# A change to a kernel

A Trainium2 kernel in Tile for eight cores. Each change is traced through the code before it is run; then its result is given, and at the end why.

## The inputs

From the reference program:

~~~python
kernel_name = 'mk_prb_d1_jaxref_r4_0bb327'
_drawn_inputs = setup_float32
def setup_float32(seed: int=0):
    np.random.seed(seed)
    _w = jnp.asarray
    def _L0_attn_setup():
        import jax, jax.numpy as jnp
        import numpy as np
        H = 16
        SEG = 512
        DIL = 8
        BLOCK_M = 64
        key = jax.random.key(0)
        k1, k2, k3 = jax.random.split(key, 3)
        B, M, D = (2, 2048, 256)
        x = jax.random.normal(k1, (B, M, D), dtype=jnp.float32)
        Wqkv = jax.random.normal(k2, (3 * D, D), dtype=jnp.float32) * 0.02
        Wout = jax.random.normal(k3, (D, D), dtype=jnp.float32) * 0.02
        return {'x': x, 'Wqkv': Wqkv, 'Wout': Wout}
    _L0_attn_in = _L0_attn_setup()
    def _L0_ffn_setup():
        import jax, jax.numpy as jnp
        import numpy as np
        HIDDEN = 256
        INTER = 1024
        key = jax.random.key(0)
        k1, k2, k3, k4, k5 = jax.random.split(key, 5)
        hidden_states = jax.random.normal(k1, (4, 512, HIDDEN), dtype=jnp.float32)
        W1 = jax.random.normal(k2, (HIDDEN, INTER), dtype=jnp.float32) * (1.0 / np.sqrt(HIDDEN))
        b1 = jax.random.normal(k3, (INTER,), dtype=jnp.float32) * 0.02
        W2 = jax.random.normal(k4, (INTER, HIDDEN), dtype=jnp.float32) * (1.0 / np.sqrt(INTER))
        b2 = jax.random.normal(k5, (HIDDEN,), dtype=jnp.float32) * 0.02
        return {'hidden_states': hidden_states, 'W1': W1, 'b1': b1, 'W2': W2, 'b2': b2}
    _L0_ffn_in = _L0_ffn_setup()
    _d = {'L0_attn_x': _L0_attn_in['x'], 'L0_attn_Wqkv': _L0_attn_in['Wqkv'], 'L0_attn_Wout': _L0_attn_in['Wout'], 'L0_ffn_W1': _L0_ffn_in['W1'], 'L0_ffn_b1': _L0_ffn_in['b1'], 'L0_ffn_W2': _L0_ffn_in['W2'], 'L0_ffn_b2': _L0_ffn_in['b2']}
    _x0 = _d['L0_attn_x']
    _d['L0_attn_x'] = jax.random.normal(jax.random.fold_in(jax.random.key(0), 1), (16, 1024, 256), dtype=_x0.dtype)
    del _x0
    return _d
def setup_float32(seed=0):
    import zlib
    import numpy as np
    out = dict(_drawn_inputs(seed))
    spreads = {}
    factors = {'L0_attn_Wqkv': 5.357, 'L0_attn_Wout': 5.332, 'L0_ffn_b1': 4.93, 'L0_ffn_b2': 3.541}
    for name, (base, spread) in spreads.items():
        noise = np.random.default_rng([zlib.crc32(name.encode()), seed]).standard_normal(out[name].shape)
        drawn = base * np.exp(spread * noise) if base else spread * noise
        out[name] = jnp.asarray(drawn.astype(out[name].dtype))
    for name, factor in factors.items():
        out[name] = (out[name] * factor).astype(out[name].dtype)
    return out
def setup_inputs():
    return {k: jnp.asarray(v).astype(jnp.bfloat16) for k, v in setup_float32(0).items()}
~~~

## The kernel

This version passes the check below.

~~~python
import numpy as np
import ml_dtypes
import concourse.bass as bass
import concourse.tile as tile
from concourse import mybir
from concourse.libnrt import ArmIdentity, get_dma_mask_from_physical
BF = mybir.dt.bfloat16
F32 = mybir.dt.float32
ACT = mybir.ActivationFunctionType
ALU = mybir.AluOpType
AX = mybir.AxisListType
NSEG = 4
NJ = 4
D = 256
INTER = 1024
PA = {ArmIdentity(k, n=128).logical: ArmIdentity(k, n=128).pa for k in range(128)}
ORDER = """
vbd:G warm:A bn_0_0:D bn_0_2:D rs_0_0:A wqt_0:P0 wqt_1:P1 xn_0_1:D rs_0_2:A xn_0_0:D wqe_1:A
xt_0_0:P2 xn_0_3:D xn_0_2:D wqe_0:A wqt_2:P3 bn_1_0:D xt_0_1:P1 xte_0_0:A b1t:P0 xte_0_1:A b1e:D
bn_1_2:D f1a_0_0:P2 wqe_2:A kk_0:P0 f1_0_6:P1 kke_0:A rs_1_0:G qq_0_1:P3 bn_2_0:D f1e_0_6:A
f1_0_0:P f1_0_2:P0 qqe_0_1:A f1_0_4:P1 f1e_0_0:A xn_1_3:G sc_0_1_0:P0 xn_1_1:D sc_0_1_1:P1
f1e_0_4:A f1_0_5:P3 xn_1_2:D xn_1_0:D f1e_0_2:A mx_0_1_0:D f1a_0_1:P2 rs_2_0:G xt_1:P1 f1e_0_5:A
qq_0_0:P0 xte_1:A mx_0_1_1:D rd_2_2:G f1_0_3:P3 f1_0_1:P xn_2_3:G qqe_0_0:A f1_1_1:P1 sb_0_1_0:D
f1e_0_1:A f1_1_5:P0 f1e_0_3:A xn_2_2:G f1_1_0:P2 sb_0_1_1:D f1e_1_1:A kk_1:P3 sc_0_0_1:P0
kke_1:A xn_2_1:G f1e_1_5:A f1_1_6:P1 bn_3_0:D f1e_1_0:A f1_1_2:P3 f1_1_4:P0 f1e_1_6:A xn_2_0:G
f1e_1_2:A sc_0_0_0:P1 f1e_1_4:D vv_0:P2 ex_0_1_0:A kb_1:G mx_0_0_1:D xt_2:P1 rd_2_1:G qq_1_0:P3
vve_0:A rs_3_0:G xte_2:A f1_1_7:P0 mx_0_0_0:D qq_1_1:P2 qqe_1_0:A f1_2_3:P1 sb_0_0_1:D xn_3_1:G
qqe_1_1:A qq_2_1:P3 f1e_2_3:A qq_2_0:P2 sb_0_0_0:D f1e_1_7:A xk_2:G sc_1_1_1:P0 qqe_2_0:A
kk_2:P1 xn_3_2:G vv_2:P0 qqe_2_1:A mx_1_1_1:D sc_1_1_0:P1 kke_2:A vve_2:A wot:P2 xn_3_3:G
ex_0_1_1:A f1_2_0:P3 mx_1_1_0:D f1_0_7:P1 woe:A f2_0_0_0:P0 rd_1_0:G sb_1_1_1:D f1e_0_7:A
f2_0_1_0:P kb_2:G ex_0_0_1:A f1_2_6:P2 xn_3_0:G sb_1_1_0:D f1_1_3:P1 f1e_2_0:A f2_0_1_1:P
f1e_2_6:A rd_1_1:G f1e_1_3:D sc_2_1_1:P0 sc_2_1_0:P1 ex_0_0_0:A xt_3:P3 rd_2_0:G mx_2_1_1:D
rd_3_3:G ad_0_1:P2 xte_3:A f1_2_5:P1 mx_2_1_0:D xk_1:G f2_0_0_1:P ln_0_1:A rd_3_2:G ad_0_0:P3
f1e_2_5:A sb_2_1_1:D f1_2_4:P2 rd_0_0:G ln_0_0:A an_0_0:P1 rd_2_3:G f1e_2_4:A sb_2_1_0:D
qq_3_1:P3 rd_1_3:G re_0_0:A f1_3_4:P2 rd_3_0:G qqe_3_1:A nm_0_0:D sc_1_0_1:P0 f1e_3_4:A xk_3:G
sc_1_0_0:P1 an_0_1:P3 mx_1_0_0:D re_0_1:A kk_3:P1 rd_0_3:G f2_0_2_0:P2 kke_3:A ex_1_1_1:A
f2_0_3_0:P rd_0_1:G mx_1_0_1:D f2_0_2_1:P kb_3:G ex_2_1_1:A f1_3_0:P1 rd_1_2:G nm_0_1:D
f2_0_3_1:P f1e_3_0:A rd_3_1:G sb_1_0_1:D op_0_1:P f1_2_2:P3 ex_1_1_0:A rd_0_2:G f1_3_1:P1
sb_1_0_0:D f1e_2_2:A op_0_0:P op_0_3:P op_0_2:P f1e_3_1:A fi_0_0:D vv_1:P3 ex_1_0_0:A
sc_2_0_0:P0 fi_0_1:D sc_2_0_1:P1 f2_1_0_0:P1 mx_2_0_0:D vve_1:A f2_1_0_1:P ex_1_0_1:A f1_2_1:P0
mx_2_0_1:D ad_1_1:P2 f1e_2_1:A ad_1_0:P3 f2_1_1_0:P ln_1_0:A sb_2_0_0:D qq_3_0:P0 re_1_0:A
f2_1_1_1:P ln_1_1:A sb_2_0_1:D an_1_0:P3 qqe_3_0:A f1_3_7:P2 re_1_1:A nm_1_0:D an_1_1:P0
f1e_3_7:A sc_3_1_1:P0 nm_1_1:D sc_3_1_0:P1 ex_2_0_0:A f2_1_2_0:P3 mx_3_1_0:D op_1_0:P f2_1_2_1:P
ex_2_1_0:A op_1_1:P mx_3_1_1:D f1_2_7:P2 ex_2_0_1:A f2_1_3_0:P fi_1_0:D f2_1_3_1:P f1e_2_7:A
sb_3_1_0:D ad_2_1:P0 ad_2_0:P1 an_2_1:P2 ln_2_0:A op_1_2:P sb_3_1_1:D op_1_3:P ln_2_1:A
f2_2_2_0:P1 re_2_1:A an_2_0:P0 fi_1_1:D sc_3_0_1:P1 re_2_0:A sc_3_0_0:P0 nm_2_1:D vv_3:P3
f2_2_2_1:P mx_3_0_0:D vve_3:A ex_3_1_0:A f1_3_2:P2 f2_2_0_0:P3 nm_2_0:D f1e_3_2:A f2_2_3_0:P
mx_3_0_1:D ex_3_1_1:A f2_2_3_1:P op_2_2:P f1_3_6:P0 sb_3_0_0:D op_2_3:P f1e_3_6:A ad_3_1:P2
fi_2_1:D f2_2_1_0:P ex_3_0_0:A op_2_1:P sb_3_0_1:D op_2_0:P f2_2_0_1:P ln_3_1:A f1_3_3:P0
ex_3_0_1:A f2_2_1_1:P f1e_3_3:D an_3_1:P1 re_3_1:A fi_2_0:D ad_3_0:P2 f1_3_5:P0 ln_3_0:A
nm_3_1:D an_3_0:P3 f1e_3_5:D re_3_0:A f2_3_2_0:P0 nm_3_0:D f2_3_2_1:P op_3_2:P f2_3_1_0:P2
fi_3_2:D f2_3_1_1:P op_3_1:P f2_3_3_0:P1 fi_3_1:D op_3_3:P f2_3_3_1:P f2_3_0_0:P1 fi_3_3:D
f2_3_0_1:P op_3_0:P fi_3_0:D
"""
PE_SUB = []
WARM = 7
F1_HALVES = [(0, 0), (0, 1)]
SPLIT = 2
STORES = """
own_0_0 own_0_1 own_0_2 own_0_3 recv_0 recv_1 recv_2 recv_3 own_1_0 own_1_1 recv_4 own_1_2
own_1_3 recv_5 recv_6 recv_7 own_2_2 own_2_3 recv_8 recv_9 own_2_0 own_2_1 recv_10 recv_11
own_3_2 own_3_1 recv_12 own_3_3 recv_13 own_3_0 recv_14 recv_15 recv_16
"""
PO_POOLS = "spsp"
def input_shard_spec():
    return {"L0_attn_x": (("core_a", "core_b", "hbm"), None, None)}
def kernel(tc, ins, outs):
    nc = tc.nc
    x, Wqkv, Wout = ins["L0_attn_x"], ins["L0_attn_Wqkv"], ins["L0_attn_Wout"]
    W1, b1, W2, b2 = ins["L0_ffn_W1"], ins["L0_ffn_b1"], ins["L0_ffn_W2"], ins["L0_ffn_b2"]
    out = outs[0]
    xv = x.rearrange("b t d -> (b t) d").rearrange("(s j p) d -> s p j d", s=NSEG, j=NJ, p=128)
    ov = out.rearrange("b t d -> (b t) d").rearrange(
        "(r s j p) d -> s j p r d", r=8, s=NSEG, j=NJ, p=128)
    ident_d = nc.inline_tensor(np.eye(128, dtype=ml_dtypes.bfloat16), name="ident_c")
    p = np.arange(128)
    mask_np = np.stack([((p // 16) % 2 == 0), ((p // 16) % 2 == 1)], axis=1).astype(np.float32)
    mask_d = nc.inline_tensor(mask_np, name="mask_c")
    with (
        tc.sbuf_pool(name="const", bufs=1) as cp,
        tc.sbuf_pool(name="persist", bufs=1) as pp,
        tc.sbuf_pool(name="work", bufs=2) as wp,
        tc.psum_pool(name="ps_sc", bufs=1) as ps_sc,
        tc.psum_pool(name="ps_p", bufs=1) as ps_p,
    ):
        xs = [pp.tile([128, NJ, D], BF, name=f"x{s}") for s in range(NSEG)]
        ident = cp.tile([128, 128], BF, name="ident")
        mask = cp.tile([128, 2], F32, name="mask")
        wqkv_raw = cp.tile([128, 6, D], BF, name="wqkv_raw")
        wout_raw = cp.tile([128, 2, D], BF, name="wout_raw")
        w1 = cp.tile([128, 2, INTER], BF, name="w1")
        w2 = cp.tile([128, 8, D], BF, name="w2")
        b1r = cp.tile([8, 128], BF, name="b1r")
        b2b = cp.tile([128, D], BF, name="b2b")
        wqkv_v = Wqkv.rearrange("(c p) d -> p c d", p=128)
        nc.sync.dma_start(out=xs[0][:, 0:2], in_=xv[0][:, 0:2])
        nc.scalar.dma_start(out=xs[0][:, 2:4], in_=xv[0][:, 2:4])
        nc.sync.dma_start(out=wqkv_raw[:, 0:2], in_=wqkv_v[:, 0:2])
        nc.scalar.dma_start(out=ident[:], in_=ident_d[:, :])
        for e in (2, 4):
            nc.sync.dma_start(out=wqkv_raw[:, e:e + 2], in_=wqkv_v[:, e:e + 2])
        nc.sync.dma_start(out=xs[1][:], in_=xv[1])
        nc.sync.dma_start(out=b1r[:], in_=b1.rearrange("(c p) -> c p", p=128))
        nc.sync.dma_start(out=mask[:], in_=mask_d[:, :])
        w1_v = W1.rearrange("(c p) i -> p c i", p=128)
        for i in (0, 512):
            nc.sync.dma_start(out=w1[:, :, i:i + 512], in_=w1_v[:, :, i:i + 512])
        nc.sync.dma_start(out=xs[2][:], in_=xv[2])
        nc.sync.dma_start(out=xs[3][:], in_=xv[3])
        nc.sync.dma_start(out=wout_raw[:], in_=Wout.rearrange("(c p) d -> p c d", p=128))
        nc.sync.dma_start(out=w2[:], in_=W2.rearrange("(c p) d -> p c d", p=128))
        nc.sync.dma_start(out=b2b[:], in_=b2[:].partition_broadcast(128))
        vbd = pp.tile([128, NSEG, 8, 32], BF, name="vbd")
        wqkvT = cp.tile([128, 2, 3 * D], BF, name="wqkvT")
        woutT = cp.tile([128, 2, D], BF, name="woutT")
        b1T = cp.tile([128, 8], F32, name="b1T")
        rx = pp.tile([128, NSEG, 7, NJ, D], BF, name="rx")
        def per_seg(pool, shape, dt, name):
            return [pool.tile(shape, dt, name=f"{name}{s}") for s in range(NSEG)]
        sts = per_seg(pp, [128, NJ, 6], F32, "st")
        mvs = per_seg(pp, [128, NJ, 2], F32, "mv")
        lnvs = per_seg(pp, [128, NJ], F32, "lnv")
        rstds = per_seg(pp, [128, NJ], F32, "rstd")
        xns = per_seg(pp, [128, NJ, D], BF, "xn")
        xnTs = per_seg(pp, [128, 2, 512], BF, "xnT")
        qTs = per_seg(pp, [128, 2, 512], BF, "qT")
        kbds = per_seg(pp, [128, 2, 2, 64], BF, "kbd")
        xbs = per_seg(pp, [128, NJ, D], F32, "xb")
        hTs = per_seg(pp, [128, 8, 512], BF, "hT")
        atTs = qTs
        ofs = xns
        live = {}
        czs = [pp.tile([128, 4, 32], BF, name=f"cz{k}") for k in range(2)] if PE_SUB else []
        wz = xns[NSEG - 1][:].rearrange("p a b -> p (a b)")[:, 0:512]
        mhalf = cp.tile([128, NJ], F32, name="mhalf")
        eps_ln = cp.tile([128, 1], F32, name="eps_ln")
        eps_den = cp.tile([128, 1], F32, name="eps_den")
        onesbd = cp.tile([128, 32], BF, name="onesbd")
        ws = per_seg(pp, [128, 8, 512], BF, "w")
        sds = [pp.tile([128, 1024], BF, name=f"sd{k}") for k in range(4 if PE_SUB else 5)]
        sds.append(wqkv_raw[:].rearrange("p a b -> p (a b)")[:, 0:1024])
        free_sd = list(range(len(sds)))
        def wtile(s):
            return ws[s]
        E = mybir.EngineType
        by_letter = {"P": nc.tensor, "A": nc.scalar, "D": nc.vector, "G": nc.gpsimd}
        banks = [ps_p.tile([128, 512], F32, name=f"p{k}") for k in range(4)]
        scs = [ps_sc.tile([128, 2, 512], F32, name=f"sc{k}") for k in range(2)]
        slot = [0]
        def bank(shape, dt):
            t = banks[slot[0]][:] if dt is F32 else banks[slot[0]][:].bitcast(dt)
            t = t[:, 0:int(np.prod(shape[1:]))]
            return t if len(shape) == 2 else t.rearrange("p (a b) -> p a b", a=shape[1])
        def copy(eng, dst, src):
            (nc.scalar.copy if eng is nc.scalar else nc.vector.tensor_copy)(dst, src)
        def xk(s, dc):
            return xnTs[s][:, dc].rearrange("p (k e) -> p k e", e=8)[:, :, 0]
        def u_warm(eng):
            nc.scalar.preload_act_table_set("natural_log_exp_and_others")
        def u_vbd(eng):
            nc.gpsimd.memset(vbd[:], 0.0)
            nc.gpsimd.memset(onesbd[:], 0.0)
            nc.gpsimd.memset(onesbd[0:64, 0:16], 1.0)
            nc.gpsimd.memset(onesbd[64:128, 16:32], 1.0)
            if PE_SUB:
                for cz in czs:
                    nc.gpsimd.memset(cz[:], 0.0)
        def u_wqt(eng, part):
            e0, e1 = ((0, 2), (2, 4), (4, 6))[part]
            pt = live["wq", part] = bank([128, 2, (e1 - e0) * 128], BF)
            for dc in range(2):
                for ec in range(e0, e1):
                    nc.tensor.transpose(pt[:, dc, (ec - e0) * 128:(ec - e0 + 1) * 128],
                                        wqkv_raw[:, ec, dc * 128:(dc + 1) * 128], ident[:])
        def u_wqe(eng, part):
            e0, e1 = ((0, 2), (2, 4), (4, 6))[part]
            copy(eng, wqkvT[:, :, e0 * 128:e1 * 128], live["wq", part][:])
        def u_b1t(eng):
            live["b1"] = bank([128, 8], BF)
            nc.tensor.transpose(live["b1"][:], b1r[:], ident[0:8, 0:8])
        def u_b1e(eng):
            copy(eng, b1T[:], live["b1"][:])
        def u_wot(eng):
            pt = live["wo"] = bank([128, 2, D], BF)
            for dc in range(2):
                for ec in range(2):
                    nc.tensor.transpose(pt[:, dc, ec * 128:(ec + 1) * 128],
                                        wout_raw[:, ec, dc * 128:(dc + 1) * 128], ident[:])
        def u_woe(eng):
            copy(eng, woutT[:], live["wo"][:])
        def u_bn(eng, s, a):
            b = a + 2 if s < 2 else NJ
            for j in range(a, b):
                nc.vector.bn_stats(sts[s][:, j, :], xs[s][:, j, :])
            for j in range(a, b):
                nc.vector.bn_aggr(mvs[s][:, j, :], sts[s][:, j, :])
        def u_rs(eng, s, a):
            b = a + 2 if s == 0 else NJ
            if eng is nc.scalar:
                nc.scalar.activation(lnvs[s][:, a:b], mvs[s][:, a:b, 1], ACT.Ln, bias=eps_ln[:])
                nc.scalar.activation(rstds[s][:, a:b], lnvs[s][:, a:b], ACT.Exp, scale=-0.5)
            else:
                nc.gpsimd.tensor_scalar(lnvs[s][:, a:b], mvs[s][:, a:b, 1], 1e-5, None, ALU.add)
                nc.gpsimd.tensor_tensor(rstds[s][:, a:b], lnvs[s][:, a:b], mhalf[:, a:b], ALU.pow)
        def u_xn(eng, s, j):
            eng.tensor_scalar(xns[s][:, j, :], xs[s][:, j, :], mvs[s][:, j, 0:1],
                              rstds[s][:, j:j + 1], ALU.subtract, ALU.mult)
        def u_rd(eng, s, j):
            nc.gpsimd.tensor_tensor(xbs[s][:, j, :], xs[s][:, j, :], b2b[:], ALU.add)
        def u_xt(eng, s, h=None):
            j0, j1 = (0, NJ) if h is None else (2 * h, 2 * h + 2)
            pt = live["xt", s, h] = bank([128, 2, (j1 - j0) * 128], BF)
            for j in range(j0, j1):
                for dc in range(2):
                    nc.tensor.transpose(pt[:, dc, (j - j0) * 128:(j - j0 + 1) * 128],
                                        xns[s][:, j, dc * 128:(dc + 1) * 128], ident[:])
        def u_xte(eng, s, h=None):
            dst = xnTs[s][:] if h is None else xnTs[s][:, :, h * 256:(h + 1) * 256]
            copy(eng, dst, live["xt", s, h][:])
        def u_kk(eng, s):
            pk = live["kk", s] = bank([128, 2, 64], F32)
            for c in range(2):
                for dc in range(2):
                    nc.tensor.matmul(pk[:, c, :], wqkvT[:, dc, D + c * 128:D + (c + 1) * 128],
                                     xk(s, dc), start=(dc == 0), stop=(dc == 1))
        def u_kke(eng, s):
            pk = live["kk", s]
            if s > 0:
                kr = live["kr", s] = wp.tile([128, 2, 64], BF, name="kr")
                copy(eng, kr[:], pk[:])
                return
            for h2 in range(2):
                if eng is nc.scalar:
                    eng.activation(kbds[s][:, :, h2, :], pk[:], ACT.Copy, scale=mask[:, h2:h2 + 1])
                else:
                    eng.tensor_scalar(kbds[s][:, :, h2, :], pk[:], mask[:, h2:h2 + 1], None, ALU.mult)
        def u_kb(eng, s):
            nc.gpsimd.tensor_tensor(kbds[s][:], live["kr", s][:].unsqueeze(2).broadcast_to([128, 2, 2, 64]),
                                    mask[:].unsqueeze(1).unsqueeze(3).broadcast_to([128, 2, 2, 64]), ALU.mult)
        def u_qq(eng, s, c):
            pq = live["qq", s, c] = bank([128, 512], F32)
            for dc in range(2):
                nc.tensor.matmul(pq[:], wqkvT[:, dc, c * 128:(c + 1) * 128], xnTs[s][:, dc, :],
                                 start=(dc == 0), stop=(dc == 1))
        def u_qqe(eng, s, c):
            copy(eng, qTs[s][:, c, :], live["qq", s, c][:])
        def u_xk(eng, s):
            live["xk", s] = wp.tile([128, 2, 128], BF, name="xk")
            for h2 in range(2):
                eng.tensor_copy(live["xk", s][:, :, 64 * h2:64 * h2 + 64],
                                xnTs[s][:].rearrange("p c (k e) -> p c k e", e=8)[:, :, :, 0])
        def u_vv(eng, s):
            pv = live["vv", s] = bank([128, 8, 32], F32)
            for dc in range(2):
                if s > 0:
                    nc.tensor.matmul(pv[:].rearrange("p a b -> p (a b)"), live["xk", s][:, dc, :],
                                     wqkvT[:, dc, 2 * D:3 * D], start=(dc == 0), stop=(dc == 1))
                    continue
                for h2 in range(2):
                    nc.tensor.matmul(pv[64 * h2:64 * h2 + 64].rearrange("p a b -> p (a b)"), xk(s, dc),
                                     wqkvT[:, dc, 2 * D:3 * D], start=(dc == 0), stop=(dc == 1))
        def u_vve(eng, s):
            pv = live["vv", s]
            copy(eng, vbd[0:64, s, :, 0:16], pv[0:64, :, 0:16])
            copy(eng, vbd[64:128, s, :, 16:32], pv[64:128, :, 16:32])
        def blocks(sc):
            return sc[:].rearrange("p h (n m) -> p (h n) m", m=64)
        def u_sc(eng, s, c, h):
            sc = live["sc", s, c, h] = scs[slot[0]]
            for k in range(2):
                rows = slice(64 * h + 32 * k, 64 * h + 32 * k + 32)
                nc.tensor.matmul(sc[:, k, :], kbds[s][rows, c].rearrange("p a b -> p (a b)"),
                                 qTs[s][rows, c, :], start=True, stop=(s, c, h) not in PE_SUB)
        def u_mx(eng, s, c, h):
            if (s, c, h) in PE_SUB:
                cm = live["mx", s, c, h] = czs[PE_SUB.index((s, c, h)) % 2]
                dst = cm[:, 2 * h:2 * h + 2, 0:8]
                src = live["sc", s, c, h][:].rearrange("p h (n m) -> p h n m", m=64)
            else:
                cm = live["mx", s, c, h] = wp.tile([128, 16], F32, name="cm", bufs=4)
                dst, src = cm[:], blocks(live["sc", s, c, h])
            nc.vector.tensor_reduce(dst, src, AX.X, ALU.max)
        def u_ct(eng, s, c, h):
            pt = live["ct", s, c, h] = bank([128, 128], BF)
            nc.tensor.transpose(pt[:], live["mx", s, c, h][:].rearrange("p a b -> p (a b)"), ident[:])
        def u_cte(eng, s, c, h):
            cT = live["cT", s, c, h] = wp.tile([128, 128], BF, name="cT", bufs=2)
            rows = slice(64 * h, 64 * h + 64)
            copy(eng, cT[rows, :], live["ct", s, c, h][rows, :])
        def u_cs(eng, s, c, h):
            for k in range(2):
                rows = slice(64 * h + 32 * k, 64 * h + 32 * k + 32)
                nc.tensor.matmul(live["sc", s, c, h][:, k, :], live["cT", s, c, h][rows, :], ind[rows, :],
                                 start=False, stop=True)
        def u_sb(eng, s, c, h):
            live["sd", s, c, h] = free_sd.pop(0)
            sd = live["sb", s, c, h] = sds[live["sd", s, c, h]]
            nc.vector.tensor_tensor(sd[:, 0:1024].rearrange("p (n m) -> p n m", m=64), blocks(live["sc", s, c, h]),
                                    live["mx", s, c, h][:].unsqueeze(2).broadcast_to([128, 16, 64]),
                                    ALU.subtract)
        def u_ex(eng, s, c, h):
            g = c * 4 + 2 * h
            src = (live["sc", s, c, h][:].rearrange("p k m -> p (k m)") if (s, c, h) in PE_SUB
                   else live["sb", s, c, h][:, 0:1024])
            nc.scalar.activation(wtile(s)[:, g:g + 2, :].rearrange("p a b -> p (a b)"), src, ACT.Exp, scale=0.25)
            if (s, c, h) not in PE_SUB:
                free_sd.append(live["sd", s, c, h])
        def u_an(eng, s, c):
            pn = live["an", s, c] = bank([128, 512], F32)
            for k in range(4):
                nc.tensor.matmul(pn[32 * k:32 * k + 32, :], vbd[:, s, 4 * c + k, :], wtile(s)[:, 4 * c + k, :],
                                 start=True, stop=True)
        def u_ad(eng, s, c):
            pd = live["ad", s, c] = bank([128, 512], F32)
            for k in range(4):
                nc.tensor.matmul(pd[32 * k:32 * k + 32, :], onesbd[:], wtile(s)[:, 4 * c + k, :],
                                 start=True, stop=True)
        def u_ln(eng, s, c):
            rec = live["re", s, c] = wp.tile([128, 512], F32, name="rec", bufs=3)
            nc.scalar.activation(rec[:], live["ad", s, c][:], ACT.Ln, bias=eps_den[:])
        def u_re(eng, s, c):
            rec = live["re", s, c]
            nc.scalar.activation(rec[:], rec[:], ACT.Exp, scale=-1.0)
        def u_nm(eng, s, c):
            nc.vector.tensor_tensor(atTs[s][:, c, :], live["an", s, c][:], live["re", s, c][:], ALU.mult)
        def f1_part(s, i, cols):
            for dc in range(2):
                nc.tensor.matmul(live["f1", s, i][:, cols], w1[:, dc, i * 128:(i + 1) * 128], xnTs[s][:, dc, cols],
                                 start=(dc == 0), stop=(dc == 1))
        def u_f1a(eng, s, i):
            live["f1", s, i] = bank([128, 512], F32)
            f1_part(s, i, slice(0, 256))
        def u_f1(eng, s, i):
            if (s, i) in F1_HALVES:
                f1_part(s, i, slice(256, 512))
                return
            live["f1", s, i] = bank([128, 512], F32)
            f1_part(s, i, slice(0, 512))
        def u_f1e(eng, s, i):
            ph = live["f1", s, i]
            if eng is nc.scalar:
                eng.activation(hTs[s][:, i, :], ph[:], ACT.Relu, bias=b1T[:, i:i + 1])
            else:
                eng.tensor_scalar(hTs[s][:, i, :], ph[:], b1T[:, i:i + 1], 0.0, ALU.add, ALU.max)
        def alone(s, j):
            return s == NSEG - 1
        def po(s, j):
            if alone(s, j):
                return live["po", s, j]
            return live["po", s, j // 2][:, j % 2, :]
        def group(s, j, n_mm):
            key = ("grp", s, j if alone(s, j) else j // 2)
            units_left = live.get(key, 3 if alone(s, j) else 6)
            first = key not in live
            live[key] = units_left - 1
            return [(first and k == 0, units_left == 1 and k == n_mm - 1) for k in range(n_mm)]
        def u_f2(eng, s, j, half):
            if half == 0 and alone(s, j):
                live["po", s, j] = (scs[slot[0]][:, 0, 0:D] if PO_POOLS[j] == "s"
                                    else bank([128, D], F32)[:])
            elif half == 0 and j % 2 == 0:
                live["po", s, j // 2] = bank([128, 2, D], F32)
            for k, (start, stop) in enumerate(group(s, j, 4)):
                i = 4 * half + k
                nc.tensor.matmul(po(s, j), hTs[s][:, i, j * 128:(j + 1) * 128], w2[:, i, :],
                                 start=start, stop=stop)
        def u_op(eng, s, j):
            for dc, (start, stop) in enumerate(group(s, j, 2)):
                nc.tensor.matmul(po(s, j), atTs[s][:, dc, j * 128:(j + 1) * 128], woutT[:, dc, :],
                                 start=start, stop=stop)
        def u_fi(eng, s, j):
            if s == NSEG - 1:
                nc.vector.tensor_tensor(ofs[s][:, j, :], po(s, j), xbs[s][:, j, :], ALU.add)
            else:
                js = slice(j * 2, j * 2 + 2)
                nc.vector.tensor_tensor(ofs[s][:, js, :], live["po", s, j][:], xbs[s][:, js, :], ALU.add)
        units = {k[2:]: f for k, f in list(locals().items()) if k.startswith("u_")}
        done = []
        with tc.manual_schedule(engines={E.PE, E.Activation, E.DVE, E.Pool}):
            nc.vector.memset(wz, 0.0)
            nc.gpsimd.memset(mhalf[:], -0.5)
            nc.gpsimd.memset(eps_ln[:], 1e-5)
            nc.gpsimd.memset(eps_den[:], 1e-10)
            pz = scs[0]
            def keep_warm(n):
                for k in range(n):
                    nc.tensor.matmul(pz[:, k % 2, :], wz[:, 0:128], wz, start=True, stop=True)
            keep_warm(WARM)
            for unit in ORDER.split():
                name, letter = unit.split(":")
                letter, slot[0] = letter[0], int(letter[1:] or 0)
                kind, *idx = name.split("_")
                units[kind](by_letter[letter], *map(int, idx))
                if name == "xt_0_1":
                    keep_warm(1)
                if kind == "fi":
                    done.append(tuple(map(int, idx)))
        pieces = []
        for n, (s, j) in enumerate(done):
            cuts = SPLIT if n == len(done) - 1 else 1
            for a in [j] if s == NSEG - 1 else [2 * j, 2 * j + 1]:
                for q in range(cuts):
                    pieces.append((s, a, q * 128 // cuts, (q + 1) * 128 // cuts))
        with tc.collective(replica_groups=[list(range(8))], shared_outs=[rx[:]], sems=len(pieces)) as cc:
            for arm in tc.SwitchCoreId([mybir.EngineType.Pool, mybir.EngineType.SP], n=128):
                r = arm.logical % 8
                base = arm.logical - r
                me = PA[arm.logical]
                if r == 0:
                    total = 0
                    for q in range(1, 8):
                        total += bin(get_dma_mask_from_physical(PA[base + q].phys, me.phys)).count("1")
                    cc.wait_entry_barrier(synchronizes=[rx[:]])
                    for store in STORES.split():
                        kind, *idx = store.split("_")
                        if kind == "own":
                            s, j = map(int, idx)
                            nc.sync.dma_start(out=ov[s, j][:, 0], in_=ofs[s][:, j])
                            continue
                        k = int(idx[0])
                        s, j, p0, p1 = pieces[k]
                        cc.wait_inc(cc.sems[k], total, acquire=[rx[p0:p1, s, :, j]])
                        nc.sync.dma_start(out=ov[s, j][p0:p1, 1:8], in_=rx[p0:p1, s, :, j])
                else:
                    dst = PA[base]
                    for k, (s, j, p0, p1) in enumerate(pieces):
                        cc.remote_dma(rx[p0:p1, s, r - 1, j], ofs[s][p0:p1, j], remote_sem=cc.sems[k],
                                      pid=dst.pnc, routing_id=dst.rid,
                                      dma_engine_mask=get_dma_mask_from_physical(me.phys, dst.phys))
~~~

## The check

Each version is built for the chip and then run in the instruction-level simulator with its race detector on. The run must end, and the outputs must be finite and agree with the reference within bounds. A version can fail by a data race, a semaphore race, a deadlock, NaN or inf, wrong values, a read of memory that it has not written, or a refusal by the build. The simulator fills memory that was never written with NaN and refuses most reads of bytes that still belong to an earlier tile. Tile gives a tile its slot at its first write; tiles of one tag take their slots in the order in which the code first writes them, while other ready work may be reordered; a deadlock over slots is found when the kernel is built. The race detector takes semaphore waits and drains, with what follows from them, as order. Queue order serves between TensorE's matmuls and transposes, except in the row-tile case below; on another engine it does not order a compute instruction's write after an earlier compute instruction's read, whatever the distance. It also counts as data races, when nothing orders them, two engines on one PSUM bank and 32-partition quadrant, reads included; two matmuls from different row tiles of one tiling mode into one bank and quadrant; and two Pool instructions in which different Q7 cores both read or both write the same 16 partitions, the cores being counted from each operand's start partition. A wait on an engine's compute instruction covers its earlier compute instructions. Most reads of SBUF or PSUM bytes last written under another tensor's name are refused, padding included.

## Change 1, to the kernel above

~~~diff
--- before.py
+++ after.py
@@ -15,51 +15,51 @@
 INTER = 1024
 PA = {ArmIdentity(k, n=128).logical: ArmIdentity(k, n=128).pa for k in range(128)}
 ORDER = """
-vbd:G warm:A bn_0_0:D bn_0_2:D rs_0_0:A wqt_0:P0 wqt_1:P1 xn_0_1:D rs_0_2:A xn_0_0:D wqe_1:A
-xt_0_0:P2 xn_0_3:D xn_0_2:D wqe_0:A wqt_2:P3 bn_1_0:D xt_0_1:P1 xte_0_0:A b1t:P0 xte_0_1:A b1e:D
-bn_1_2:D f1a_0_0:P2 wqe_2:A kk_0:P0 f1_0_6:P1 kke_0:A rs_1_0:G qq_0_1:P3 bn_2_0:D f1e_0_6:A
-f1_0_0:P f1_0_2:P0 qqe_0_1:A f1_0_4:P1 f1e_0_0:A xn_1_3:G sc_0_1_0:P0 xn_1_1:D sc_0_1_1:P1
-f1e_0_4:A f1_0_5:P3 xn_1_2:D xn_1_0:D f1e_0_2:A mx_0_1_0:D f1a_0_1:P2 rs_2_0:G xt_1:P1 f1e_0_5:A
-qq_0_0:P0 xte_1:A mx_0_1_1:D rd_2_2:G f1_0_3:P3 f1_0_1:P xn_2_3:G qqe_0_0:A f1_1_1:P1 sb_0_1_0:D
-f1e_0_1:A f1_1_5:P0 f1e_0_3:A xn_2_2:G f1_1_0:P2 sb_0_1_1:D f1e_1_1:A kk_1:P3 sc_0_0_1:P0
-kke_1:A xn_2_1:G f1e_1_5:A f1_1_6:P1 bn_3_0:D f1e_1_0:A f1_1_2:P3 f1_1_4:P0 f1e_1_6:A xn_2_0:G
-f1e_1_2:A sc_0_0_0:P1 f1e_1_4:D vv_0:P2 ex_0_1_0:A kb_1:G mx_0_0_1:D xt_2:P1 rd_2_1:G qq_1_0:P3
-vve_0:A rs_3_0:G xte_2:A f1_1_7:P0 mx_0_0_0:D qq_1_1:P2 qqe_1_0:A f1_2_3:P1 sb_0_0_1:D xn_3_1:G
-qqe_1_1:A qq_2_1:P3 f1e_2_3:A qq_2_0:P2 sb_0_0_0:D f1e_1_7:A xk_2:G sc_1_1_1:P0 qqe_2_0:A
-kk_2:P1 xn_3_2:G vv_2:P0 qqe_2_1:A mx_1_1_1:D sc_1_1_0:P1 kke_2:A vve_2:A wot:P2 xn_3_3:G
-ex_0_1_1:A f1_2_0:P3 mx_1_1_0:D f1_0_7:P1 woe:A f2_0_0_0:P0 rd_1_0:G sb_1_1_1:D f1e_0_7:A
-f2_0_1_0:P kb_2:G ex_0_0_1:A f1_2_6:P2 xn_3_0:G sb_1_1_0:D f1_1_3:P1 f1e_2_0:A f2_0_1_1:P
-f1e_2_6:A rd_1_1:G f1e_1_3:D sc_2_1_1:P0 sc_2_1_0:P1 ex_0_0_0:A xt_3:P3 rd_2_0:G mx_2_1_1:D
-rd_3_3:G ad_0_1:P2 xte_3:A f1_2_5:P1 mx_2_1_0:D xk_1:G f2_0_0_1:P ln_0_1:A rd_3_2:G ad_0_0:P3
-f1e_2_5:A sb_2_1_1:D f1_2_4:P2 rd_0_0:G ln_0_0:A an_0_0:P1 rd_2_3:G f1e_2_4:A sb_2_1_0:D
-qq_3_1:P3 rd_1_3:G re_0_0:A f1_3_4:P2 rd_3_0:G qqe_3_1:A nm_0_0:D sc_1_0_1:P0 f1e_3_4:A xk_3:G
-sc_1_0_0:P1 an_0_1:P3 mx_1_0_0:D re_0_1:A kk_3:P1 rd_0_3:G f2_0_2_0:P2 kke_3:A ex_1_1_1:A
-f2_0_3_0:P rd_0_1:G mx_1_0_1:D f2_0_2_1:P kb_3:G ex_2_1_1:A f1_3_0:P1 rd_1_2:G nm_0_1:D
-f2_0_3_1:P f1e_3_0:A rd_3_1:G sb_1_0_1:D op_0_1:P f1_2_2:P3 ex_1_1_0:A rd_0_2:G f1_3_1:P1
-sb_1_0_0:D f1e_2_2:A op_0_0:P op_0_3:P op_0_2:P f1e_3_1:A fi_0_0:D vv_1:P3 ex_1_0_0:A
-sc_2_0_0:P0 fi_0_1:D sc_2_0_1:P1 f2_1_0_0:P1 mx_2_0_0:D vve_1:A f2_1_0_1:P ex_1_0_1:A f1_2_1:P0
-mx_2_0_1:D ad_1_1:P2 f1e_2_1:A ad_1_0:P3 f2_1_1_0:P ln_1_0:A sb_2_0_0:D qq_3_0:P0 re_1_0:A
-f2_1_1_1:P ln_1_1:A sb_2_0_1:D an_1_0:P3 qqe_3_0:A f1_3_7:P2 re_1_1:A nm_1_0:D an_1_1:P0
-f1e_3_7:A sc_3_1_1:P0 nm_1_1:D sc_3_1_0:P1 ex_2_0_0:A f2_1_2_0:P3 mx_3_1_0:D op_1_0:P f2_1_2_1:P
-ex_2_1_0:A op_1_1:P mx_3_1_1:D f1_2_7:P2 ex_2_0_1:A f2_1_3_0:P fi_1_0:D f2_1_3_1:P f1e_2_7:A
-sb_3_1_0:D ad_2_1:P0 ad_2_0:P1 an_2_1:P2 ln_2_0:A op_1_2:P sb_3_1_1:D op_1_3:P ln_2_1:A
-f2_2_2_0:P1 re_2_1:A an_2_0:P0 fi_1_1:D sc_3_0_1:P1 re_2_0:A sc_3_0_0:P0 nm_2_1:D vv_3:P3
-f2_2_2_1:P mx_3_0_0:D vve_3:A ex_3_1_0:A f1_3_2:P2 f2_2_0_0:P3 nm_2_0:D f1e_3_2:A f2_2_3_0:P
-mx_3_0_1:D ex_3_1_1:A f2_2_3_1:P op_2_2:P f1_3_6:P0 sb_3_0_0:D op_2_3:P f1e_3_6:A ad_3_1:P2
-fi_2_1:D f2_2_1_0:P ex_3_0_0:A op_2_1:P sb_3_0_1:D op_2_0:P f2_2_0_1:P ln_3_1:A f1_3_3:P0
-ex_3_0_1:A f2_2_1_1:P f1e_3_3:D an_3_1:P1 re_3_1:A fi_2_0:D ad_3_0:P2 f1_3_5:P0 ln_3_0:A
-nm_3_1:D an_3_0:P3 f1e_3_5:D re_3_0:A f2_3_2_0:P0 nm_3_0:D f2_3_2_1:P op_3_2:P f2_3_1_0:P2
-fi_3_2:D f2_3_1_1:P op_3_1:P f2_3_3_0:P1 fi_3_1:D op_3_3:P f2_3_3_1:P f2_3_0_0:P1 fi_3_3:D
-f2_3_0_1:P op_3_0:P fi_3_0:D
+vbd:G warm:A bn_0_0:D bn_0_2:D rs_0_0:A wqt_1:P0 xn_0_1:D wqt_0:P1 rs_0_2:A xn_0_0:D wqe_1:A
+xt_0_0:P2 xn_0_3:D xn_0_2:D wqe_0:A bn_1_0:D xt_0_1:P3 xte_0_0:A wqt_2:P0 b1t:P1 xte_0_1:A b1e:D
+f1a_0_1:P2 bn_1_2:D wqe_2:A kk_0:P1 f1_0_5:P3 kke_0:A f1_0_1:P rs_1_0:G bn_2_0:D f1_0_3:P0
+f1e_0_5:A qq_0_0:P1 f1e_0_1:A wot:P3 xn_1_1:G f1e_0_3:A qq_0_1:P2 bn_3_0:D rs_2_0:A f1a_0_0:P0
+qqe_0_1:A f1_0_0:P xn_2_2:G qqe_0_0:A sc_0_1_0:P0 sc_0_1_1:P1 f1e_0_0:A xn_2_1:D vv_0:P2
+xn_2_0:D xn_1_3:G f1_0_2:P1 xn_2_3:D woe:A mx_0_1_0:D xt_2:P0 vve_0:A f1e_0_2:A f1_0_6:P3
+xn_1_0:G mx_0_1_1:D xte_2:A f1_0_4:P2 f1_0_7:P1 xn_1_2:G f1e_0_6:A sb_0_1_0:D qq_2_1:P0
+f1e_0_7:A qq_2_0:P3 f1e_0_4:A rs_3_0:G sb_0_1_1:D xt_1:P1 qqe_2_1:A f1_2_7:P2 xte_1:A rd_0_0:G
+qqe_2_0:D sc_0_0_1:P0 sc_0_0_0:P1 kk_2:P0 xn_3_2:G f1e_2_7:A mx_0_0_1:D kk_1:P1 f1_1_2:P3
+kke_1:A ex_0_1_1:A qq_1_1:P2 kke_2:D rd_2_3:G mx_0_0_0:D f1_2_3:P1 qqe_1_1:A kb_1:G f1_2_0:P0
+f1e_1_2:A kb_2:G f2_0_0_0:P2 sb_0_0_1:D f1e_2_3:A xn_3_1:G qq_1_0:P3 f1e_2_0:A f1_1_7:P1
+sb_0_0_0:D ex_0_1_0:A rd_2_0:G sc_2_1_1:P0 f2_0_1_0:P rd_0_1:G mx_2_1_1:D f1e_1_7:A f1_1_1:P0
+xn_3_0:G qqe_1_0:A sc_2_1_0:P1 ex_0_0_1:A f1e_1_1:D ad_0_1:P1 f2_0_0_1:P sb_2_1_1:D xn_3_3:G
+ex_0_0_0:A f1_1_6:P3 f1_2_6:P0 mx_2_1_0:D rd_2_1:G f1e_1_6:A sc_1_0_0:P0 f1e_2_6:A xk_2:G
+xt_3:P3 mx_1_0_0:D ln_0_1:A rd_3_1:G f1_2_4:P0 xte_3:A rd_1_3:G ad_0_0:P1 sb_2_1_0:D f2_0_1_1:P
+rd_0_2:G f1e_2_4:A f1_3_7:P3 xk_3:G ln_0_0:A sb_1_0_0:D f1_2_2:P0 re_0_1:A rd_2_2:G an_0_1:P1
+f1e_2_2:A sc_2_0_0:P1 nm_0_1:D rd_1_0:G sc_2_0_1:P0 f1e_3_7:A an_0_0:P0 mx_2_0_0:D rd_0_3:G
+f2_0_2_0:P1 re_0_0:A rd_1_2:G qq_3_1:P3 ex_2_1_0:A nm_0_0:D xk_1:G f2_0_3_0:P mx_2_0_1:D
+qqe_3_1:A f2_0_3_1:P rd_3_0:G ex_2_1_1:A f1_1_0:P0 rd_3_3:G sb_2_0_0:D f1_2_1:P3 rd_1_1:G
+f1e_1_0:A op_0_2:P op_0_1:P f1e_2_1:A sb_2_0_1:D kk_3:P0 op_0_3:P kke_3:A op_0_0:P ex_2_0_0:A
+f2_0_2_1:P kb_3:G fi_0_0:D f1_3_4:P3 rd_3_2:G ex_2_0_1:A fi_0_1:D sc_1_1_1:P1 sc_3_1_0:P0
+ad_2_1:P0 mx_3_1_0:D f1e_3_4:A vv_2:P2 qq_3_0:P1 ln_2_1:A f1_2_5:P3 mx_1_1_1:D qqe_3_0:A
+f1_3_5:P0 f1e_2_5:A f1_1_5:P1 sb_3_1_0:D f1e_3_5:A f2_2_2_0:P3 vve_2:A f2_2_2_1:P f1e_1_5:A
+sb_1_1_1:D ad_2_0:P0 re_2_1:A an_2_1:P2 an_2_0:P1 ln_2_0:A nm_2_1:D sc_1_0_1:P0 sc_1_1_0:P1
+re_2_0:A f1_1_3:P0 mx_1_0_1:D f1_1_4:P2 f1e_1_3:A f2_2_3_0:P nm_2_0:D ex_1_1_1:A f2_2_0_0:P0
+mx_1_1_0:D vv_1:P1 f2_2_0_1:P vve_1:A f1e_1_4:A f2_2_1_0:P sb_1_0_1:D op_2_0:P ex_1_0_0:A
+op_2_3:P op_2_1:P sb_1_1_0:D f2_2_1_1:P ex_1_0_1:A f2_2_3_1:P fi_2_0:D op_2_2:P ex_1_1_0:A
+sc_3_0_0:P0 fi_2_1:D sc_3_1_1:P1 ad_1_0:P1 an_1_0:P2 mx_3_1_1:D ln_1_0:A an_1_1:P0 ad_1_1:P3
+f2_1_2_0:P1 ln_1_1:A sb_3_1_1:D f2_1_3_0:P re_1_0:A f2_1_0_0:P3 re_1_1:A nm_1_0:D f2_1_1_0:P
+ex_3_1_1:A nm_1_1:D sc_3_0_1:P1 f1_3_2:P2 ex_3_1_0:A mx_3_0_1:D op_1_3:P f2_1_3_1:P f1e_3_2:A
+mx_3_0_0:D op_1_2:P ad_3_1:P0 vv_3:P2 ln_3_1:A f2_1_2_1:P sb_3_0_1:D vve_3:A op_1_0:P re_3_1:A
+f1_3_6:P0 fi_1_1:D f1_3_1:P2 f1e_3_6:A f2_1_1_1:P sb_3_0_0:D ex_3_0_1:A f1_3_0:P1 f2_1_0_1:P
+f1e_3_0:D ex_3_0_0:A op_1_1:P f1_3_3:P0 fi_1_0:D f1e_3_1:A ad_3_0:P1 f1e_3_3:D an_3_0:P3
+ln_3_0:A an_3_1:P2 f2_3_0_0:P1 nm_3_1:D re_3_0:A f2_3_3_0:P0 nm_3_0:D f2_3_0_1:P op_3_0:P
+f2_3_3_1:P fi_3_0:D op_3_3:P f2_3_2_0:P0 fi_3_3:D f2_3_1_0:P1 op_3_1:P op_3_2:P f2_3_2_1:P
+f2_3_1_1:P fi_3_2:D fi_3_1:D
 """
 PE_SUB = []
 WARM = 7
 F1_HALVES = [(0, 0), (0, 1)]
 SPLIT = 2
 STORES = """
-own_0_0 own_0_1 own_0_2 own_0_3 recv_0 recv_1 recv_2 recv_3 own_1_0 own_1_1 recv_4 own_1_2
-own_1_3 recv_5 recv_6 recv_7 own_2_2 own_2_3 recv_8 recv_9 own_2_0 own_2_1 recv_10 recv_11
-own_3_2 own_3_1 recv_12 own_3_3 recv_13 own_3_0 recv_14 recv_15 recv_16
+own_0_0 own_0_1 own_0_2 own_0_3 recv_0 recv_1 recv_2 recv_3 own_2_0 own_2_1 own_2_2 own_2_3
+recv_4 recv_5 recv_6 recv_7 own_1_2 own_1_3 recv_8 own_1_0 own_1_1 recv_9 recv_10 recv_11
+own_3_0 own_3_3 recv_12 own_3_2 recv_13 own_3_1 recv_14 recv_15 recv_16
 """
 PO_POOLS = "spsp"
 def input_shard_spec():
~~~

### Trace

1. The diff, hunk by hunk.
 - `ORDER` is replaced. The unit functions, tiles and pools are unchanged. What moves is the trace order, the engine letters (`rs_2_0` to A; `qqe_2_0` and `kke_2` to D) and the slot digits. It touches `banks[0..3]`, `scs[0..1]`, the `sds` list, and the `wp` tags `kr`, `xk`, `cm` and `rec`.
 - `STORES` is replaced: segment 2 is now stored before segment 1, and segment 3 in the order 0, 3, 2, 1. It touches `cc.sems` and `rx`.

2. Does a bank get overwritten before its reader is traced at the start? `wqt_1:P0` is read by `wqe_1`, `wqt_0:P1` by `wqe_0`, `xt_0_0:P2` by `xte_0_0` and `xt_0_1:P3` by `xte_0_1`. `wqt_2:P0` follows `wqe_1`, and `b1t:P1` follows `wqe_0`. `f1a_0_1:P2` follows `xte_0_0`. `kk_0:P1` follows `b1e`, and `f1_0_5:P3` follows `xte_0_1`. The late half `f1_0_1` lands in bank 2 after both `dc` passes of `f1a_0_1`, so its `start` clears only bits of finished columns. Each holder is read before the next writer.

3. Middle banks. `vv_0:P2` follows `qqe_0_1`, `xt_2:P0` follows `f1e_0_0`, and `xt_1:P1` follows `f1e_0_7`. `f2_0_0_0:P2` follows `qqe_1_1`, and bank 2 stays with that group through `op_0_0` until `fi_0_0`; no unit in between names bank 2. `f2_0_2_0:P1` follows `nm_0_1`, which read `an_0_1:P1`. `vv_2:P2` comes after `fi_0_0`. Bank contents are sound here.

4. Are operands written before they are read? `xt_2` comes after `xn_2_2`, `xn_2_1`, `xn_2_0` and `xn_2_3`; `xt_1` and `xt_3` likewise follow four `xn` units each. `rs_2_0:A` reads `mvs[2]` after `bn_2_0`, and its scalar branch takes `b = NJ`. `ad_0_1` follows both `ex_0_1_*`. `f2_0_0_1` follows `f1e_0_4` to `f1e_0_7`. The moved copies to D read PSUM and write SBUF, legal for VectorE.

5. `scs` reuse: `sc_0_0_1:P0` follows `sb_0_1_0`, `sc_0_0_0:P1` follows `sb_0_1_1`, `sc_2_1_1:P0` follows `sb_0_0_1`, and `sc_1_0_0:P0` follows `sb_2_1_1`. The `free_sd` list has six entries: the first four `sb` units take 0, 1, 2, 3, and `ex_0_1_1` and `ex_0_1_0` return 1 and 0. `sb_2_1_1` takes 4, and `sb_2_1_0` takes 5, the `wqkv_raw` view whose transposes are long past. No empty pop up to there.

6. `STORES` against `pieces`. The `fi` order is 0_0, 0_1, 2_0, 2_1, 1_1, 1_0, 3_0, 3_3, 3_2, 3_1. Pieces 0–3 are segment 0, 4–7 segment 2, 8–9 are (1,2) and (1,3), 10–11 are (1,0) and (1,1), 12 is (3,0), 13 is (3,3), 14 is (3,2), and 15–16 are halves of (3,1). That is 17 pieces, and `recv_0` to `recv_16` occur once each. The sender loop uses the same list, so each semaphore keeps one total.

7. Rotating tags. `kr` has `bufs=2` from the pool: its writers are `kke_1`, `kke_2`, `kke_3`, and the readers `kb_1` and `kb_2` come before `kke_3`. That third write finds slot 0 freed by `kb_1`. `rec` has `bufs=3`: `ln_0_1` and `ln_0_0` take two, `ln_2_1` the third, and `ln_2_0` needs the first, last read by `nm_0_1`, which is earlier. Both close.

8. The tag `xk`: `live["xk", s] = wp.tile([128, 2, 128], BF, name="xk")`, from `wp` with `bufs=2`, so two slots for three tiles (s = 1, 2, 3). Writers in the old order were `xk_2`, then `vv_2` reads, then `xk_1`, `xk_3`. In the new order they are `xk_2:G`, `xk_3:G`, `xk_1:G`. Slot 0 goes to `xk_2`, slot 1 to `xk_3`, and `xk_1` needs a release. The readers are `vv_2:P2`, `vv_3:P2` and `vv_1:P1`, through `live["xk", s][:, dc, :]`. The earliest possible release comes with `vv_2`.

9. Where is `vv_2` relative to `xk_1`? `xk_1:G` sits in `nm_0_0:D xk_1:G f2_0_3_0:P`. `vv_2:P2` sits several lines later, in `ad_2_1:P0 mx_3_1_0:D f1e_3_4:A vv_2:P2`. Pool therefore stops at `xk_1` until TensorE reaches `vv_2`. A late reader alone is not a cycle, so the question is whether TensorE can reach it while Pool is stopped.

10. TensorE units between the two points: `f2_0_3_0`, `f2_0_3_1`, `f1_1_0`, `f1_2_1`, `op_0_*`, `kk_3`, `f2_0_2_1`, `f1_3_4`, `sc_1_1_1:P1`, `sc_3_1_0:P0`, `ad_2_1`, then `vv_2`. Of these `sc_3_1_0` reads `kbds[3][rows, c]`. For `s > 0`, `u_kke` writes only `kr` and returns; `kbds[3]` is written only by `kb_3`, through `nc.gpsimd.tensor_tensor(kbds[s][:], ...)`. In `ORDER`, `kb_3:G` stands after `f2_0_2_1:P`, well after `xk_1:G`, on the same Pool queue.

11. The cycle: `xk_1` (Pool) waits for the slot of `xk_2`, held until `vv_2` (TensorE). `vv_2` is behind `sc_3_1_0` on TensorE, which needs `kbds[3]` from `kb_3`. `kb_3` is behind `xk_1` on Pool. The other slot gives no escape, since `xk_3` is held until `vv_3`, later still.

12. Could reordering break the cycle? The units are traced under `tc.manual_schedule(engines={E.PE, E.Activation, E.DVE, E.Pool})`, naming both queues as written. The Trainium skill's PSUM page says the Pool queue is strict FIFO and that matmuls start and complete in program order; only weight loads may be pulled ahead. Nothing lets `kb_3` pass `xk_1`, or `vv_2` pass `sc_3_1_0`.

13. Remaining units briefly: `f2_2_2_0:P3` and `f2_1_2_0:P1` open their pair groups on the even `j`, before `f2_2_3_0` and `f2_1_3_0`. In segment 3, `f2_3_0_0` and `f2_3_2_0` take `scs[1]` and `scs[0]`, and `f2_3_3_0` and `f2_3_1_0` take `banks[0]` and `banks[1]`, after `sb_3_0_*`, `f1e_3_3` and `ln_3_0`. These raise no earlier fault.

14. Weighing: the bank, operand and store changes hold where traced. The slot cycle on `xk` is certain for the written queue orders and would be met as slots are assigned during the build, before any value exists. The forecast is a deadlock over the two `xk` slots.

Verdict before the run: it deadlocks (chance of passing: 4 in 100).

### Result

The version deadlocked.

~~~text
concourse.bass_interp.DeadlockException: Deadlock detected!
Tile xk_552 (needed by I-553, InstTensorCopy from kernel.py::250) is waiting for a slot of tag 'xk' (without tag= or offset=, a tile's tag is its name) of pool 'work' (bufs=2); all of that tag's slots are held by xk_480, xk_513.
If the tiles on a line above must be live at the same time, raise bufs= for their tag or give some of them another tag.
Core 0, ins I-554, InstTensorCopy from kernel.py::250 deadlocked waiting for instruction I-553, InstTensorCopy from kernel.py::250 to start in instruction I-554
Core 0, ins I-566, InstTensorTensor from kernel.py::209 deadlocked waiting for instruction I-554, InstTensorCopy from kernel.py::250 to start in instruction I-566
Core 0, ins I-570, InstTensorTensor from kernel.py::209 deadlocked waiting for instruction I-566, InstTensorTensor from kernel.py::209 to start in instruction I-570
Core 0, ins I-574, InstTensorTensor from kernel.py::209 deadlocked waiting for instruction I-570, InstTensorTensor from kernel.py::209 to start in instruction I-574
Core 0, ins I-597, InstTensorTensor from kernel.py::238 deadlocked waiting for instruction I-574, InstTensorTensor from kernel.py::209 to start in instruction I-597
Core 0, ins I-601, InstTensorTensor from kernel.py::209 deadlocked waiting for instruction I-597, InstTensorTensor from kernel.py::238 to start in instruction I-601
Core 0, ins I-606, InstMatmult from kernel.py::272 deadlocked waiting for instruction I-597, InstTensorTensor from kernel.py::238 to complete in instruction I-606
Core 0, ins I-607, InstMatmult from kernel.py::272 deadlocked waiting for instruction I-597, InstTensorTensor from kernel.py::238 to complete in instruction I-607
Core 0, ins I-607, InstMatmult from kernel.py::272 deadlocked waiting for instruction I-606, InstMatmult from kernel.py::272 to start in instruction I-607
Core 0, ins I-608, InstMatmult from kernel.py::316 deadlocked waiting for instruction
~~~

## Trying a fix

Step 11 found this cycle: the message's `xk_552`, needed by I-553, is `xk_1`; holders `xk_480` and `xk_513` are `xk_2` and `xk_3`. I-597 at line 238 is `kb_3`, awaited by `sc_3_1_0`. Moving `xk_1` behind `vv_2` frees Pool without more SBUF.

~~~diff
--- before.py
+++ after.py
@@ -33,9 +33,9 @@
 rd_0_2:G f1e_2_4:A f1_3_7:P3 xk_3:G ln_0_0:A sb_1_0_0:D f1_2_2:P0 re_0_1:A rd_2_2:G an_0_1:P1
 f1e_2_2:A sc_2_0_0:P1 nm_0_1:D rd_1_0:G sc_2_0_1:P0 f1e_3_7:A an_0_0:P0 mx_2_0_0:D rd_0_3:G
-f2_0_2_0:P1 re_0_0:A rd_1_2:G qq_3_1:P3 ex_2_1_0:A nm_0_0:D xk_1:G f2_0_3_0:P mx_2_0_1:D
+f2_0_2_0:P1 re_0_0:A rd_1_2:G qq_3_1:P3 ex_2_1_0:A nm_0_0:D f2_0_3_0:P mx_2_0_1:D
 qqe_3_1:A f2_0_3_1:P rd_3_0:G ex_2_1_1:A f1_1_0:P0 rd_3_3:G sb_2_0_0:D f1_2_1:P3 rd_1_1:G
 f1e_1_0:A op_0_2:P op_0_1:P f1e_2_1:A sb_2_0_1:D kk_3:P0 op_0_3:P kke_3:A op_0_0:P ex_2_0_0:A
 f2_0_2_1:P kb_3:G fi_0_0:D f1_3_4:P3 rd_3_2:G ex_2_0_1:A fi_0_1:D sc_1_1_1:P1 sc_3_1_0:P0
-ad_2_1:P0 mx_3_1_0:D f1e_3_4:A vv_2:P2 qq_3_0:P1 ln_2_1:A f1_2_5:P3 mx_1_1_1:D qqe_3_0:A
+ad_2_1:P0 mx_3_1_0:D f1e_3_4:A vv_2:P2 xk_1:G qq_3_0:P1 ln_2_1:A f1_2_5:P3 mx_1_1_1:D qqe_3_0:A
 f1_3_5:P0 f1e_2_5:A f1_1_5:P1 sb_3_1_0:D f1e_3_5:A f2_2_2_0:P3 vve_2:A f2_2_2_1:P f1e_1_5:A
 sb_1_1_1:D ad_2_0:P0 re_2_1:A an_2_1:P2 an_2_0:P1 ln_2_0:A nm_2_1:D sc_1_0_1:P0 sc_1_1_0:P1
~~~

`kb_3` and all `rd` units now precede `xk_1` on Pool, so TensorE reaches `vv_2`, which frees a slot, and `vv_1` still follows `xk_1`. No Pool unit stands behind it. Space is unchanged. Recounting the four banks, both `scs` tiles, `sds`, `cm`, `rec` and `kr` to the end shows each old value read before reuse; an unseen race in the new order remains the risk. Chance of passing: 91 in 100.

The patched version passed the check.

The pass confirms that the cycle over `xk` is gone and that no second fault hid behind it for the check; it was not run on a chip. The patch cures the fault: Pool reaches `kb_3` without waiting for `vv_2`. It gives up only the early place of `xk_1`, and keeps the rest of the new `ORDER` and `STORES`. The code shows no other tag with the same slip: `kr`, `cm` and `rec` close.

## Why change 1 failed

The deciding rule is the one stated under the check: a tile gets its slot at its first write, and the tiles of one tag are first written in the order of the code. With two slots, the third `xk` tile waits for a last read. That wait is harmless only if the reader can be reached while the writing queue stands still, and `manual_schedule` keeps the queues as written.

Before the change the third write was `xk_3`, and `vv_2`, which frees a slot, was traced ahead of it with no need of any Pool unit behind `xk_3`.

On a chip. The build stops while the instructions are being ordered, so no program exists and nothing reaches a chip.

The trace in hindsight. Step 1's list of changed engine letters is incomplete: `xn_1_0`, `xn_1_1` and `xn_1_2` also move to G, `xn_2_0`, `xn_2_1`, `xn_2_3`, `f1e_1_1` and `f1e_3_0` to D, and `f1e_1_3`, `f1e_1_4` and `f1e_3_5` to A; none of these is in the cycle. Steps 8 to 11 decided it, and they hold; so does step 12 on the fixed queues. The failing build stopped too early to test the bank, operand and store findings of steps 2 to 6 and 13. The patched version, which keeps those orders, passed, and so agrees with them.

To carry over. When a manual order moves the writers of a rotating tag, list its first writes and last reads in the new order. Then check whether the reader that frees the slot stands behind work that needs an instruction queued after the waiting write.
